# A change to a kernel

A Trainium2 kernel in raw Bass. Each change is traced through the code before it is run; then its result is given, and at the end why.

## The inputs

From the reference program:

~~~python
kernel_name = 'mk_recurrent_d1_jaxref_r4_831326'
_drawn_inputs = setup_inputs
def setup_inputs(seed: int=0):
    np.random.seed(seed)
    _w = jnp.asarray
    def _L0_attn_setup():
        import jax, jax.numpy as jnp
        import numpy as np
        from math import sqrt
        EMBED_DIM = 256
        NUM_HEADS = 16
        HEAD_DIM = EMBED_DIM // NUM_HEADS
        CAUSAL = True
        key = jax.random.key(seed)
        ks = jax.random.split(key, 5)
        B, S, E = (2, 512, EMBED_DIM)
        x = jax.random.normal(ks[0], (B, S, E), dtype=jnp.float32)
        scale = 1.0 / sqrt(E)
        Wq = jax.random.normal(ks[1], (E, E), dtype=jnp.float32) * scale
        Wk = jax.random.normal(ks[2], (E, E), dtype=jnp.float32) * scale
        Wv = jax.random.normal(ks[3], (E, E), dtype=jnp.float32) * scale
        Wo = jax.random.normal(ks[4], (E, E), dtype=jnp.float32) * scale
        return {'x': x, 'Wq': Wq, 'Wk': Wk, 'Wv': Wv, 'Wo': Wo}
    _L0_attn_in = _L0_attn_setup()
    def _L0_ffn_setup():
        import jax, jax.numpy as jnp
        import numpy as np
        DIM = 256
        HIDDEN = 768
        SCALE = 1.0 / 127.0
        def _dequant(w_int, dtype):
            return w_int.astype(dtype) * jnp.asarray(SCALE, dtype)
        key = jax.random.key(seed)
        k_x, k_g, k_u, k_d = jax.random.split(key, 4)
        x = jax.random.normal(k_x, (4, 512, DIM), dtype=jnp.float32)
        w_gate = jax.random.randint(k_g, (HIDDEN, DIM), -127, 128, dtype=jnp.int32)
        w_up = jax.random.randint(k_u, (HIDDEN, DIM), -127, 128, dtype=jnp.int32)
        w_down = jax.random.randint(k_d, (DIM, HIDDEN), -127, 128, dtype=jnp.int32)
        return {'x': x, 'w_gate': w_gate, 'w_up': w_up, 'w_down': w_down}
    _L0_ffn_in = _L0_ffn_setup()
    _d = {'L0_attn_x': _L0_attn_in['x'], 'L0_attn_Wq': _L0_attn_in['Wq'], 'L0_attn_Wk': _L0_attn_in['Wk'], 'L0_attn_Wv': _L0_attn_in['Wv'], 'L0_attn_Wo': _L0_attn_in['Wo'], 'L0_ffn_w_gate': _L0_ffn_in['w_gate'], 'L0_ffn_w_up': _L0_ffn_in['w_up'], 'L0_ffn_w_down': _L0_ffn_in['w_down']}
    _x0 = _d['L0_attn_x']
    _d['L0_attn_x'] = jax.random.normal(jax.random.fold_in(jax.random.key(seed), 1), (16, 512, 256), dtype=_x0.dtype)
    del _x0
    return _d
def setup_inputs(seed=0):
    import zlib
    import numpy as np
    out = dict(_drawn_inputs(seed))
    spreads = {}
    factors = {}
    for name, (base, spread) in spreads.items():
        noise = np.random.default_rng([zlib.crc32(name.encode()), seed]).standard_normal(out[name].shape)
        drawn = base * np.exp(spread * noise) if base else spread * noise
        out[name] = jnp.asarray(drawn.astype(out[name].dtype))
    for name, factor in factors.items():
        out[name] = (out[name] * factor).astype(out[name].dtype)
    return out
~~~

## The kernel

This version passes the check below. Parts that the changes do not touch are left out, as marked.

~~~python
import concourse.bass as bass
from concourse import mybir
from contextlib import ExitStack
FP32, F32R, BF16, INT32 = mybir.dt.float32, mybir.dt.float32r, mybir.dt.bfloat16, mybir.dt.int32
ACT = mybir.ActivationFunctionType
ALU = mybir.AluOpType
AX = mybir.AxisListType
P = 128
B, S, E = 16, 512, 256
LOOPS = (B - 3) // 2
H = 16
D = E // H
F = 768
KT = E // P
FT = F // P
TT = S // P
PAIRS = H // 2
HALF = 2 * P
STACK = 64
MROW = STACK - 2
VW = D + 1
SCALE_W = 1.0 / 127.0
SCALE_S = 1.0 / D ** 0.5
EPS = 1e-5
MASKED = -3.0e38
COUNT = dict(
    f_tr=1, f_qk=4, f_v=2, f_gu=FT, f_dn=2, f_op=2, f_mt=2, f_sm=22, f_st=20, f_pv=12,
    d_ln=3, d_rs=1, d_rc=2, d_xn=1, d_xh=1, d_xl=1, d_qh=4, d_ql=4, d_v=2, d_t=FT, d_a=FT, d_h=FT,
    d_hh=FT, d_hl=FT, d_t2=2, d_g=2, d_y=2, d_fin=2, d_nmh=2, d_nml=2, d_sm=22, d_ex=20,
    d_mk=20, d_ov=4, d_on=2, d_oh=2, d_ol=2)
MAXIMA = [(i, range(j, j + together)) for first in (0, PAIRS // 2) for i, together in ((0, 4), (1, 2), (2, 1), (3, 1))
          for j in range(first, first + PAIRS // 2, together)]
PIECES = [[(0, 0, 0)], [(1, 0, 0)], [(0, 1, 0), (0, 3, 384)], [(1, 1, 0), (1, 3, 384)], [(0, 2, 0), (1, 2, 256)]]
RELEASED = dict(tr="d_xl", qk="d_ql", v="d_v", gu="d_h", dn="d_g", op="d_y", mt="d_nml", sm="d_sm", st="d_ex")
WIDTH = dict(tr=2, qk=1, v=1, gu=2, dn=1, op=1, mt=1, sm=2, st=2)
FILL = dict(tr=.5, qk=1.4, v=1.4, gu=1.9, dn=2.8, op=1.4, mt=.1, sm=.2, st=.3, pv=.9, mk=.2)
HELD = dict(tr=2.5, qk=1.2, v=.8, gu=3., dn=1.5, op=1., mt=1., sm=1.6, st=1.3)
RING = 7
def one(kind, ahead, *ks):
    return [(kind, ahead, k) for k in ks]
def beats():
    maxima = {0: one("sm", 0, 17), 1: one("sm", 0, 18), 2: one("sm", 0, 19, 20), 3: one("sm", 0, 21), 4: [],
              5: one("sm", 1, 0), 6: one("sm", 1, 1, 2), 7: one("sm", 1, 3, 4), 8: one("sm", 1, 5), 9: one("sm", 1, 6),
              10: one("sm", 1, 7, 8), 11: one("sm", 1, 9, 10), 12: one("sm", 1, 11), 13: one("sm", 1, 12),
              14: one("sm", 1, 13, 14), 15: one("sm", 1, 15, 16)}
    halved = {0: one("ga", 0, 5), 1: one("hs", 0, 5), 6: one("ga", 1, 0) + one("hs", 1, 0), 8: one("ga", 1, 1) + one("hs", 1, 1),
              10: one("ga", 1, 2) + one("hs", 1, 2), 13: one("ga", 1, 3) + one("hs", 1, 3), 14: one("ga", 1, 4) + one("hs", 1, 4)}
    fill = {0: one("tr", 1, 0) + one("qk", 1, 0) + one("ld", 2, 0) + one("xr", -1, 0),
            1: one("qk", 1, 1) + one("ls", 1, 0) + one("od", -1, 1),
            2: one("ls", 1, 1) + one("or", -1, 1) + one("qk", 1, 2),
            3: one("ls", 1, 2) + one("ob", -1, 1) + one("dn", 0, 1),
            4: one("mt", 0, 1) + one("qk", 1, 3) + one("on", -1, 1),
            5: one("os", -1, 1) + one("ls", 1, 3) + one("gu", 1, 0),
            6: one("op", -1, 0),
            7: one("gu", 1, 1),
            8: one("od", 0, 0) + one("op", -1, 1) + one("v", 1, 0) + one("la", 2, 0),
            9: one("or", 0, 0) + one("gu", 1, 2),
            10: one("ob", 0, 0) + one("v", 1, 1),
            11: one("on", 0, 0) + one("dn", 1, 0),
            12: one("os", 0, 0) + one("mt", 1, 0) + one("gu", 1, 3),
            13: one("lb", 2, 0) + one("gu", 1, 4),
            14: [],
            15: one("gu", 1, 5)}
    units = []
    for n in range(16):
        g, r = divmod(n, 4)
        units += one("st", 0, *[5 * g + u for u in ((0, 1), (2, 3), (4,), ())[r]]) + maxima[n]
        units += one("pv", 0, 3 * g + r - 1) if r else []
        units += [u for u in halved.get(n, []) if u[0] == "ga"]
        units += [("mk", ahead, k) for _, ahead, k in maxima[n]]
        units += [u for u in halved.get(n, []) if u[0] == "hs"] + fill[n]
    return units
def banked(units):
    free, out = [0.] * RING, []
    for now in range(3):
        free, out, held, now = [max(0., t - 100.) for t in free], [], {}, 0.
        for kind, ahead, k in units:
            if kind in WIDTH:
                w = WIDTH[kind]
                spots = range(0, RING - 1, 2) if w == 2 else (6, 4, 5, 2, 3, 0, 1)
                at = min(spots, key=lambda n: max([now] + free[n:n + w]))
                held[kind, k] = banks = tuple(range(at, at + w))
                now = max([now] + free[at:at + w]) + FILL[kind]
                free[at:at + w] = [now + HELD[kind]] * w
            else:
                banks = held.get((dict(mk="sm", ga="gu").get(kind), k), ())
                now += FILL.get(kind, 0.)
            out.append((kind, ahead, k, banks))
        free = [t - now + 100. for t in free]
    return [(kind, ahead, k, banks or held.get((dict(ga="gu").get(kind), k), ())) for kind, ahead, k, banks in out]
PERIOD = banked(beats())
def schedule(last=True, current=True, following=True, after_next=True):
    kept = {-1: last, 0: current, 1: following, 2: after_next}
    return [u for u in PERIOD if kept[u[1]]]
def build(nc, x, wqT, wkT, wvT, woT, wgT, wuT, wdT, out, scratch_o, scratch_r):
    with ExitStack() as ctx:
        def sb(name, shape, dt=FP32):
            return ctx.enter_context(nc.sbuf_tensor(name, shape, dt))
        def sem(name):
            return ctx.enter_context(nc.semaphore(name))
        W = {w: [sb(f"w{w}_{part}", [P, k, n]) for part in ("hi", "lo")]
             for w, k, n in (("k", KT, E), ("q", KT, E), ("v", KT, E), ("g", KT, F), ("u", KT, F), ("d", FT, E), ("o", KT, E))}
        XR = sb("x_again", [P, TT, E])
        XIN = sb("x_in", [P, TT, E])
        XN = sb("xn", [P, TT, E])
        STATS = sb("stats", [P, TT, 6])
        MV = sb("mv", [P, TT, 2])
        VAR = sb("var", [P, TT])
        RSTD = sb("rstd", [P, TT])
        MINUS_HALF = sb("minus_half", [P, TT])
        XT = [sb(f"xt_{part}", [P, KT, S]) for part in ("hi", "lo")]
        QKP = [sb(f"qk_{part}", [P, 2, S]) for part in ("hi", "lo")]
        QS = [sb(f"q_stack{i}", [P, PAIRS, S]) for i in range(2)]
        KS = [sb(f"k_stack{i}", [P, PAIRS, S]) for i in range(2)]
        V = [sb(f"v{i}", [P, TT, H, VW]) for i in range(2)]
        MX = sb("row_max", [P, 2, P])
        NM = [sb(f"neg_max_{part}", [64, P]) for part in ("hi", "lo")]
        PR = sb("probs", [P, 4, 2, 512])
        O = sb("o", [P, 2, S])
        OC = sb("o_compact", [P, S])
        SUMS = sb("sums", [64, 64])
        RSUMS = sb("sum_reciprocals", [64, 64])
        RDEN = sb("o_reciprocals", [P, S])
        OT = [sb(f"o_{part}", [P, KT, S]) for part in ("hi", "lo")]
        T = sb("tanh", [P, 2, 2 * HALF])
        HF = sb("h", [P, 2, 2 * HALF])
        HT = [sb(f"h_{part}", [P, FT, HALF]) for part in ("hi", "lo")]
        T2 = sb("tanh_out", [P, 2 * E])
        GATES = sb("gates", [P, 2, TT, E])
        G = [GATES[:, i, :, :] for i in range(2)]
        Y = sb("y", [P, 2 * E])
        LOW = sb("low_parts", [P, 4])
        LOW1 = sb("low_parts_all", [1, 1])
        FLAG = sb("low_parts_used", [1, 1], INT32)
        IDF = sb("identity", [P, P])
        IDB = sb("identity_bf16", [P, P], BF16)
        MASK = sb("causal_mask", [P, 4, P], BF16)
        ZERO = sb("zeros", [P, 512], BF16)
        PS = ctx.enter_context(nc.psum_tensor("bank", [P, RING, 512], FP32))
        PVB = ctx.enter_context(nc.psum_tensor("values", [P, 512], FP32))
# ... lines 141 to 143 left out
        s_w = {w: sem(f"s_w{w}") for w in W}
        c_wf, c_wh, c_wl = sem("c_wf"), sem("c_wh"), sem("c_wl")
        s_xr, s_sum, s_rst = sem("s_xr"), sem("s_sum"), sem("s_rst")
        s_x, s_out = sem("s_x"), sem("s_out")
        s_m = [sem(f"s_m{i}") for i in range(2)]
        s_stack = [sem(f"s_stack{i}") for i in range(4)]
        s_ost = [sem(f"s_ost{i}") for i in range(2)]
        s_oc = [sem(f"s_oc{i}") for i in range(2)]
        def r(ap):
            return ap.bitcast(F32R)
        def both(banks):
            return PS[:, banks[0]:banks[0] + 2, :]
        def nth(name, beta, k):
            return beta * COUNT[name] + k + 1
        def wait(e, s, value, apart=False):
            if isinstance(value, int) and value <= 0:
                return
            e.wait_ge(s, value)
            if (apart or e is nc.sync) and not isinstance(value, int):
                e.sem_inc(s_passed, 1)
        def after(e, name, beta, k, apart=False):
            wait(e, sems[name], nth(name, beta, k), apart)
        def signal(ins, name):
            ins.then_inc(sems[name], 1)
# ... lines 168 to 172 left out
        def weights_split(e, beta, w):
            if isinstance(beta, int) and beta == 0:
                wait(e, c_wl, ORDER.index(w) + 1)
        short = [False]
        def u_ld(en, e, beta, par, k, banks, prev):
            if en == "sp":
                after(e, "d_xn", beta - 1, 0)
                e.dma_start(XIN[:], x[beta].rearrange("(t p) e -> p t e", p=P)).then_inc(s_x, 16)
        def u_xr(en, e, beta, par, k, banks, prev):
            if en == "sp":
                wait(e, s_out, 32 * beta)
                e.dma_start(XR[:], x[beta].rearrange("(t p) e -> p t e", p=P)).then_inc(s_xr, 16)
        def u_la(en, e, beta, par, k, banks, prev):
            if en == "dve":
                wait(e, s_x, 16 * (beta + 1))
                for t in range(TT):
                    last = e.bn_stats(STATS[:, t, :], XIN[:, t, :])
# ... lines 190 to 199 left out
        def u_lb(en, e, beta, par, k, banks, prev):
            if en == "dve":
                after(e, "d_rs", beta, 0)
                after(e, "f_tr", beta - 1, 0)
                for t in range(TT):
                    last = e.tensor_scalar(XN[:, t, :], XIN[:, t, :], MV[:, t, 0:1], RSTD[:, t:t + 1],
                                           ALU.subtract, ALU.mult)
                signal(last, "d_xn")
        def u_tr(en, e, beta, par, k, banks, prev):
            if en == "pe":
                after(e, "d_xn", beta, 0)
                prev(e)
                for kt in range(KT):
                    for t in range(TT):
                        last = e.transpose(PS[:, banks[kt], t * P:(t + 1) * P], XN[:, t, kt * P:(kt + 1) * P], IDF[:])
                signal(last, "f_tr")
            elif en == "act":
                after(e, "f_tr", beta, 0)
                signal(e.activation(r(XT[0][:]), both(banks), ACT.Copy), "d_xh")
            elif en == "dve":
                after(e, "d_xh", beta, 0)
                signal(e.tensor_tensor(r(XT[1][:]), both(banks), XT[0][:], ALU.subtract), "d_xl")
        def u_qk(en, e, beta, par, k, banks, prev):
            w, m, slot = "kqkq"[k], k // 2, k % 2
            if en == "pe":
                after(e, "d_xl", beta, 0)
                weights_split(e, beta, w)
                prev(e)
                for t in range(KT):
                    last = parts_product(PS[:, banks[0], :], [part[:, t, m * P:(m + 1) * P] for part in W[w]],
                                         [part[:, t, :] for part in XT], t == 0, t == KT - 1)
                signal(last, "f_qk")
            elif en == "act":
                after(e, "f_qk", beta, k)
                wait(e, s_stack[(k + 2) % 4], 96 * (beta + m))
                signal(e.activation(r(QKP[0][:, slot, :]), PS[:, banks[0], :], ACT.Copy), "d_qh")
            elif en == "dve":
                after(e, "d_qh", beta, k)
                signal(e.tensor_tensor(r(QKP[1][:, slot, :]), PS[:, banks[0], :], QKP[0][:, slot, :], ALU.subtract), "d_ql")
        def u_ls(en, e, beta, par, k, banks, prev):
            if en == "sp":
                m, slot = k // 2, k % 2
                after(e, "d_ql", beta, k)
                half = slice(m * PAIRS // 2, (m + 1) * PAIRS // 2)
                stack, order = ((KS[par], (0, 0, 1)), (QS[par], (0, 1, 0)))[slot]
                for n, part in enumerate(order):
                    for parity in range(2):
                        at = 64 * parity + D * n
                        e.dma_start(stack[at:at + D, half, :], QKP[part][64 * parity:64 * parity + 64, slot, :])\
                         .then_inc(s_stack[k], 16)
        def u_v(en, e, beta, par, k, banks, prev):
            if en == "pe":
                weights_split(e, beta, "v")
                prev(e)
                for j in range(2):
                    t = 2 * k + j
                    for kt in range(KT):
                        last = parts_product(PS[:, banks[0], j * E:(j + 1) * E], [part[:, kt, t * P:(t + 1) * P] for part in XT],
                                             [part[:, kt, :] for part in W["v"]], kt == 0, kt == KT - 1)
                signal(last, "f_v")
            elif en == "act":
                after(e, "f_v", beta, k)
                signal(e.activation(V[par][:, 2 * k:2 * k + 2, :, 0:D].rearrange("p t h d -> p (t h) d"),
                                    PS[:, banks[0], :].rearrange("p (h d) -> p h d", d=D), ACT.Copy), "d_v")
        def u_gu(en, e, beta, par, k, banks, prev):
            half, pair = divmod(k, FT // 2)
            if en == "pe":
# ... lines 267 to 273 left out
                                                 [part[:, kt, f * P:(f + 1) * P] for part in W[w]],
                                                 [part[:, kt, half * HALF:(half + 1) * HALF] for part in XT],
                                                 kt == 0, kt == KT - 1, ((0, 0), (0, 1), (1, 0))[:2 if short[0] else 3])
                signal(last, "f_gu")
            elif en == "act":
                after(e, "f_gu", beta, k)
                after(e, "d_h", beta, k - 2)
                signal(e.activation(T[:, k % 2, :], PS[:, banks[0], :], ACT.Tanh, scale=0.5 * SCALE_W), "d_t")
        def u_ga(en, e, beta, par, k, banks, prev):
            slot = k % 2
            if en == "dve":
                after(e, "d_t", beta, k)
                signal(e.scalar_tensor_tensor(out=T[:, slot, :], in0=T[:, slot, :], scalar=1.0, in1=PS[:, banks[0], :],
                                              op0=ALU.add, op1=ALU.mult), "d_a")
                after(e, "d_a", beta, k)
                after(e, "d_hl", beta, k - 2)
                signal(e.scalar_tensor_tensor(out=HF[:, slot, :], in0=PS[:, banks[1], :], scalar=0.5 * SCALE_W * SCALE_W,
                                              in1=T[:, slot, :], op0=ALU.mult, op1=ALU.mult), "d_h")
        def u_hs(en, e, beta, par, k, banks, prev):
            f, slot = 2 * (k % (FT // 2)), k % 2
            if en == "act":
# ... lines 295 to 299 left out
                after(e, "d_hh", beta, k)
                signal(e.tensor_tensor(r(HT[1][:, f:f + 2, :]).rearrange("p f s -> p (f s)"), HF[:, slot, :],
                                       HT[0][:, f:f + 2, :].rearrange("p f s -> p (f s)"), ALU.subtract), "d_hl")
        def u_dn(en, e, beta, par, k, banks, prev):
            if en == "pe":
                after(e, "d_hl", beta, FT // 2 * (k + 1) - 1)
                weights_split(e, beta, "d")
                prev(e)
                for j in range(2):
                    for f in range(FT):
                        last = parts_product(PS[:, banks[0], j * E:(j + 1) * E], [part[:, f, j * P:(j + 1) * P] for part in HT],
                                             [part[:, f, :] for part in W["d"]], f == 0, f == FT - 1,
                                             ((0, 0), (1, 0), (0, 1))[:2 if short[0] else 3])
                signal(last, "f_dn")
            elif en == "act":
                after(e, "f_dn", beta, k)
                after(e, "d_g", beta, k - 1)
                signal(e.activation(T2[:], PS[:, banks[0], :], ACT.Tanh, scale=0.5 * SCALE_W), "d_t2")
            elif en == "dve":
                after(e, "d_t2", beta, k)
                signal(e.scalar_tensor_tensor(out=G[par][:, 2 * k:2 * k + 2, :].rearrange("p t e -> p (t e)"), in0=T2[:],
                                              scalar=1.0, in1=PS[:, banks[0], :], op0=ALU.add, op1=ALU.mult), "d_g")
        def u_sm(en, e, beta, par, k, banks, prev):
            i, pairs = MAXIMA[k]
            keys, half = P * (i + 1), k // (len(MAXIMA) // 2)
            if en == "pe":
                if k % (len(MAXIMA) // 2) == 0:
                    for which in range(2):
                        wait(e, s_stack[2 * half + which], 96 * (beta + 1))
                prev(e)
                for j, pair in enumerate(pairs):
                    for parity, n in enumerate(banks):
                        low = 64 * parity
                        nc.tensor.matmul(PS[:, n, j * keys:(j + 1) * keys],
                                         r(QS[par][low:low + MROW, pair, i * P:(i + 1) * P]),
                                         r(KS[par][low:low + MROW, pair, 0:keys]), start=j == 0, stop=False,
                                         skip_group_check=True)
        def u_mk(en, e, beta, par, k, banks, prev):
            i, pairs = MAXIMA[k]
            keys, n, half = P * (i + 1), len(pairs), k // (len(MAXIMA) // 2)
            if en == "pe":
                for m in banks:
                    scores = PS[:, m, 0:n * keys].rearrange("p (n t) -> p n t", n=n)
                    last = nc.tensor.matmul(scores[:, :, i * P:keys], IDB[:], MASK[:, 0:n, :], start=False, stop=True,
                                            skip_group_check=True)
                signal(last, "f_sm")
            elif en == "dve":
                after(e, "f_sm", beta, k)
                at = pairs[0] % (PAIRS // 2)
                rows = MX[:, half, 32 * half:32 * half + 32].rearrange("p (b n i) -> p b n i", b=2, i=TT)[:, :, at:at + n, i]
                scores = PS[:, banks[0]:banks[0] + 2, 0:n * keys].rearrange("p b (n t) -> p b n t", n=n)
                signal(e.tensor_reduce(rows, scores, axis=AX.X, op=ALU.max), "d_sm")
        def u_mt(en, e, beta, par, k, banks, prev):
# ... lines 353 to 355 left out
                signal(e.transpose(PS[:, banks[0], 0:P], MX[:, k, :], IDF[:]), "f_mt")
            elif en == "act":
                after(e, "f_mt", beta, k)
                wait(e, s_m[k], 64 * beta)
                signal(e.activation(r(NM[0][half, :]), PS[half, banks[0], 0:P], ACT.Copy, scale=-1.0), "d_nmh")
            elif en == "dve":
                after(e, "d_nmh", beta, k)
                signal(e.scalar_tensor_tensor(out=r(NM[1][half, :]), in0=PS[half, banks[0], 0:P], scalar=-1.0, in1=NM[0][half, :],
                                              op0=ALU.mult, op1=ALU.subtract), "d_nml")
            elif en == "sp":
                after(e, "d_nml", beta, k)
                for parity in range(2):
                    for part in range(2):
                        row = 64 * parity + MROW + part
                        e.dma_start(QS[par][row:row + 1, 4 * k:4 * k + 4, :].rearrange("o a (i s) -> o (a i) s", i=TT),
                                    NM[part][32 * k + 16 * parity:32 * k + 16 * parity + 16, :]).then_inc(s_m[k], 16)
        def u_st(en, e, beta, par, k, banks, prev):
            g, kind = divmod(k, len(PIECES))
            if en == "pe":
                if k % 10 == 0:
                    wait(e, s_m[k // 10], 64 * (beta + 1))
                prev(e)
                for cp, j, at in PIECES[kind]:
                    for parity, n in enumerate(banks):
                        low, pair, w = 64 * parity, 2 * g + cp, S - j * P
                        last = nc.tensor.matmul(PS[:, n, at:at + w], r(KS[par][low:low + STACK, pair, j * P:(j + 1) * P]),
                                                r(QS[par][low:low + STACK, pair, j * P:S]), start=True, stop=True)
                signal(last, "f_st")
            elif en == "act":
                before, kind_before = divmod(k - 4, len(PIECES))
                after(e, "f_pv", beta, 3 * before + kind_before // 2)
                after(e, "f_st", beta, k)
                signal(e.activation(PR[:, k % 4, :, :], both(banks), ACT.Exp, scale=SCALE_S), "d_ex")
            elif en == "pool":
                after(e, "d_ex", beta, k, apart=True)
                for starts in (((0, 2, 512),), ((0, 2, 512),), ((0, 2, 512), (384, 2, 512)),
                               ((0, 2, 512), (384, 2, 512)), ((0, 4, 256),))[kind]:
                    at, many, apart = starts
                    diag = PR[:, k % 4, :, :].rearrange("p b s -> p (b s)").rearrange("p (m s) -> p m s", s=apart)[:, :, at:at + P]
                    last = e.affine_select(out=diag, in_=diag, compare_op=ALU.is_ge, fill=0.0, base=0,
                                           pattern=[[0, many], [1, P]], channel_multiplier=-1)
                signal(last, "d_mk")
# ... lines 398 to 422 left out
        def heads8(k):
            return scratch_o[k * 2 * P:(k + 1) * 2 * P, :].rearrange("(h r) s -> h r s", r=32)
# ... lines 425 to 438 left out
        def u_ob(en, e, beta, par, k, banks, prev):
            if en == "sp":
                wait(e, s_rst, 32 * beta + 16 * (k + 1))
                e.dma_start(RDEN[:], scratch_r[k].rearrange("h (o s) -> h o s", o=1).to_broadcast([8, D, S])).then_inc(s_oc[k], 16)
        def u_on(en, e, beta, par, k, banks, prev):
            if en == "pool":
                wait(e, s_oc[k], 32 * (beta + 1))
                signal(e.tensor_tensor(OC[:], OC[:], RDEN[:], ALU.mult), "d_on")
        def u_os(en, e, beta, par, k, banks, prev):
            if en == "act":
                after(e, "d_on", beta, k)
# ... lines 450 to 453 left out
        def u_op(en, e, beta, par, k, banks, prev):
# ... lines 455 to 462 left out
                signal(last, "f_op")
            elif en == "dve":
                after(e, "f_op", beta, k)
                after(e, "d_fin", beta, k - 1)
                signal(e.scalar_tensor_tensor(out=Y[:], in0=PS[:, banks[0], :], scalar=0.5 * SCALE_W,
                                              in1=G[par][:, 2 * k:2 * k + 2, :].rearrange("p t e -> p (t e)"),
                                              op0=ALU.mult, op1=ALU.mult), "d_y")
            elif en == "pool":
                after(e, "d_y", beta, k)
                if k == 0:
                    wait(e, s_xr, 16 * (beta + 1))
                rows = XR[:, 2 * k:2 * k + 2, :].rearrange("p t e -> p (t e)")
                signal(e.tensor_tensor(rows, Y[:], rows, ALU.add), "d_fin")
            elif en == "sp":
                after(e, "d_fin", beta, k)
                e.dma_start(out[beta].rearrange("(t p) e -> p t e", p=P)[:, 2 * k:2 * k + 2, :],
                            XR[:, 2 * k:2 * k + 2, :]).then_inc(s_out, 16)
        def u_wt(en, e, beta, par, k, banks, prev):
            w, src, stage, free = WEIGHTS[k]
            if en == "sp":
                wait(e, c_wl, free)
                dst = stage if src.dtype == FP32 else stage.bitcast(INT32)
                e.dma_start(dst.rearrange("p (t n) -> p t n", t=src.shape[0] // P),
                            src.rearrange("(t p) n -> p t n", p=P)).then_inc(s_w[w], 16)
            elif en == "act":
                if src.dtype == FP32:
                    e.wait_ge(s_w[w], 16)
                else:
                    e.wait_ge(c_wf, "gud".index(w) + 1)
                e.activation(r(W[w][0][:]).rearrange("p t n -> p (t n)"), stage, ACT.Copy).then_inc(c_wh, 1)
            elif en == "dve":
                e.wait_ge(s_w[w], 16)
# ... lines 495 to 497 left out
                e.tensor_tensor(r(W[w][1][:]).rearrange("p t n -> p (t n)"), stage,
                                W[w][0][:].rearrange("p t n -> p (t n)"), ALU.subtract).then_inc(c_wl, 1)
        def u_fl(en, e, beta, par, k, banks, prev):
            if en == "dve" and k == 0:
                e.wait_ge(c_wl, len(W))
# ... lines 503 to 507 left out
            elif en == "dve":
                e.wait_ge(s_flag, 5)
                e.tensor_reduce(LOW1[:], PVB[0:1, 0:P], axis=AX.X, op=ALU.max).then_inc(s_flag, 1)
                e.wait_ge(s_flag, 6)
                e.tensor_scalar(FLAG[:], LOW1[:], 0.0, None, ALU.is_gt).then_inc(s_flag, 1)
            elif en == "pe" and k == 1:
                e.wait_ge(s_flag, 4)
                e.transpose(PVB[0:1, 0:P], LOW[:, 3:4], IDF[:]).then_inc(s_flag, 1)
        UNIT = dict(wt=u_wt, ld=u_ld, xr=u_xr, la=u_la, lb=u_lb, tr=u_tr, qk=u_qk, ls=u_ls, v=u_v, gu=u_gu, ga=u_ga, hs=u_hs,
                    fl=u_fl, dn=u_dn, sm=u_sm, mk=u_mk, mt=u_mt, st=u_st, pv=u_pv, od=u_od, ob=u_ob, on=u_on, os=u_os, op=u_op)
        UNIT["or"] = u_or
        def step(en, e, b, parity, units, users):
            for kind, ahead, k, banks in units:
                def prev(e, *also, banks=banks, ahead=ahead):
                    latest = {u[0]: u for u in sorted([users[n] for n in banks if n in users] + [(kind, ahead, k) for kind, k in also])}
                    for last, last_ahead, last_k in latest.values():
                        after(e, RELEASED[last], b + last_ahead, last_k)
                UNIT[kind](en, e, b + ahead, (parity + ahead) % 2, k, banks, prev)
                if kind in RELEASED:
                    users.update((n, (kind, ahead, k)) for n in banks)
            return {n: (kind, ahead - 1, k) for n, (kind, ahead, k) in users.items()}
        stage_p = PR[:].rearrange("p a b c -> p (a b c)")
        stage_g = GATES[:].rearrange("p a t e -> p (a t e)")
        WEIGHTS = [
# ... lines 532 to 534 left out
        ORDER = [w for w, *_ in WEIGHTS]
        def first_step(en, e):
            for kind in ("ld", "la", "lb"):
                UNIT[kind](en, e, 0, 0, 0, (), None)
            if en == "pool":
                for v in V:
                    e.memset(v[:], 1.0).then_inc(s_const, 1)
                for i in range(2):
                    e.memset(KS[i][:], 1.0).then_inc(s_const, 1)
                    e.memset(QS[i][:], 0.0).then_inc(s_const, 1)
                e.memset(MX[:], 0.0).then_inc(s_const, 1)
            for k in ((0, 1, 2, 3, 4, 5) if en == "sp" else (0, 1)):
                u_wt(en, e, 0, 0, k, (), None)
            if en == "sp":
                e.wait_ge(s_const, 14)
            units = schedule(last=False, current=False)
            at = {(kind, k): i for i, (kind, _, k, _) in enumerate(units)}
            before = {at["mk", 0]: ("wt", ()), at["gu", 0]: ("wt", (2, 3)), at["v", 0]: ("wt", (4, 5)), at["dn", 0]: ("wt", (6,)), at["mt", 0]: ("fl", (0,))}
            users, start = {}, 0
            for i in sorted(before):
                users = step(en, e, -1, 1, units[start:i], users)
                users = {n: (kind, ahead + 1, k) for n, (kind, ahead, k) in users.items()}
# ... lines 557 to 580 left out
        def run(en, e):
            users = first_step(en, e)
            if en == "sp":
                e.wait_ge(s_const, 15)
            if en in ("act", "sp"):
                wait(e, c_wl, len(W))
            if en != "pe":
                later_steps(en, e, users)
                return
            e.wait_ge(s_const, 15)
            e.wait_ge(s_flag, 7)
            large = e.value_load(FLAG[0:1, 0:1], min_val=0, max_val=1)
            with e.If(large):
                short[0] = False
                later_steps(en, e, dict(users))
            with e.Else():
                short[0] = True
                later_steps(en, e, dict(users))
        block = ctx.enter_context(nc.Block())
        @block.gpsimd
        def _(e):
            e.memset(IDF[:], 0.0).then_inc(s_const, 1)
            e.memset(IDB[:], 0.0).then_inc(s_const, 1)
            e.memset(MASK[:], 0.0).then_inc(s_const, 1)
            e.memset(ZERO[:], 0.0).then_inc(s_const, 1)
            e.memset(MINUS_HALF[:], -0.5).then_inc(s_const, 1)
            e.wait_ge(s_const, 5)
            for m in (IDF, IDB):
                e.affine_select(out=m[:], in_=m[:], compare_op=ALU.not_equal, fill=1.0, base=0,
                                pattern=[[-1, P]], channel_multiplier=1).then_inc(s_const, 1)
            e.affine_select(out=MASK[:], in_=MASK[:], compare_op=ALU.is_ge, fill=MASKED, base=0,
                            pattern=[[0, 4], [-1, P]], channel_multiplier=1).then_inc(s_const, 1)
            run("pool", e)
        @block.sync
        def _(e):
            run("sp", e)
            e.wait_ge(s_out, 32 * B)
        @block.scalar
        def _(e):
            run("act", e)
        @block.vector
        def _(e):
            run("dve", e)
        @block.tensor
        def _(e):
            e.wait_ge(s_const, 8)
            nc.tensor.matmul(PVB[:], ZERO[:, 0:P], ZERO[:], start=True, stop=True).then_inc(s_fixed, 1)
            run("pe", e)
_IN = [("x", "L0_attn_x"), ("wqT", "L0_attn_Wq"), ("wkT", "L0_attn_Wk"), ("wvT", "L0_attn_Wv"), ("woT", "L0_attn_Wo"),
       ("wgT", "L0_ffn_w_gate"), ("wuT", "L0_ffn_w_up"), ("wdT", "L0_ffn_w_down")]
def kernel(**inputs):
# ... lines 632 to 636 left out
    for name, source in _IN:
# ... lines 638 to 643 left out
        args.append(nc.dram_tensor(name, a.shape, mybir.dt.from_np(a.dtype), kind="ExternalInput").ap())
    out = nc.dram_tensor("out", [B, S, E], FP32, kind="ExternalOutput").ap()
    scratch_o = nc.dram_tensor("scratch_o", [H * 32, S], FP32).ap()
    scratch_r = nc.dram_tensor("scratch_r", [KT, 8, S], FP32).ap()
# ... lines 648 to 651 left out
~~~

## The check

Each version is built for the chip and then run in the instruction-level simulator with its race detector on. The run must end, and the outputs must be finite and agree with the reference within bounds. A version can fail by a data race, a semaphore race, a deadlock, NaN or inf, wrong values, a read of memory that it has not written, or a refusal by the build. The simulator fills memory that was never written with NaN and refuses most reads of bytes that still belong to an earlier tile.

## Change 1, to the kernel above

~~~diff
--- before.py
+++ after.py
@@ -17,14 +17,14 @@
 PAIRS = H // 2
 HALF = 2 * P
 STACK = 64
-MROW = STACK - 2
+MROW = 3
 VW = D + 1
 SCALE_W = 1.0 / 127.0
 SCALE_S = 1.0 / D ** 0.5
 EPS = 1e-5
 MASKED = -3.0e38
 COUNT = dict(
-    f_tr=1, f_qk=4, f_v=2, f_gu=FT, f_dn=2, f_op=2, f_mt=2, f_sm=22, f_st=20, f_pv=12,
+    f_tr=1, f_qk=4, f_v=2, f_gg=FT, f_gu=FT, f_dn=2, f_op=2, f_mt=2, f_sm=22, f_st=20, f_pv=12,
     d_ln=3, d_rs=1, d_rc=2, d_xn=1, d_xh=1, d_xl=1, d_qh=4, d_ql=4, d_v=2, d_t=FT, d_a=FT, d_h=FT,
     d_hh=FT, d_hl=FT, d_t2=2, d_g=2, d_y=2, d_fin=2, d_nmh=2, d_nml=2, d_sm=22, d_ex=20,
     d_mk=20, d_ov=4, d_on=2, d_oh=2, d_ol=2)
@@ -43,32 +43,29 @@
               5: one("sm", 1, 0), 6: one("sm", 1, 1, 2), 7: one("sm", 1, 3, 4), 8: one("sm", 1, 5), 9: one("sm", 1, 6),
               10: one("sm", 1, 7, 8), 11: one("sm", 1, 9, 10), 12: one("sm", 1, 11), 13: one("sm", 1, 12),
               14: one("sm", 1, 13, 14), 15: one("sm", 1, 15, 16)}
-    halved = {0: one("ga", 0, 5), 1: one("hs", 0, 5), 6: one("ga", 1, 0) + one("hs", 1, 0), 8: one("ga", 1, 1) + one("hs", 1, 1),
-              10: one("ga", 1, 2) + one("hs", 1, 2), 13: one("ga", 1, 3) + one("hs", 1, 3), 14: one("ga", 1, 4) + one("hs", 1, 4)}
-    fill = {0: one("tr", 1, 0) + one("qk", 1, 0) + one("ld", 2, 0) + one("xr", -1, 0),
-            1: one("qk", 1, 1) + one("ls", 1, 0) + one("od", -1, 1),
-            2: one("ls", 1, 1) + one("or", -1, 1) + one("qk", 1, 2),
-            3: one("ls", 1, 2) + one("ob", -1, 1) + one("dn", 0, 1),
-            4: one("mt", 0, 1) + one("qk", 1, 3) + one("on", -1, 1),
-            5: one("os", -1, 1) + one("ls", 1, 3) + one("gu", 1, 0),
-            6: one("op", -1, 0),
-            7: one("gu", 1, 1),
-            8: one("od", 0, 0) + one("op", -1, 1) + one("v", 1, 0) + one("la", 2, 0),
+    halved = {0: one("hs", 0, 5), 6: one("hs", 1, 0), 8: one("hs", 1, 1), 10: one("hs", 1, 2), 14: one("hs", 1, 3), 15: one("hs", 1, 4)}
+    fill = {0: one("qk", 1, 0) + one("ld", 2, 0) + one("xr", -1, 0),
+            1: one("od", -1, 1) + one("ls", 1, 0) + one("qk", 1, 1),
+            2: one("or", -1, 1) + one("ls", 1, 1) + one("qk", 1, 2),
+            3: one("ls", 1, 2) + one("qk", 1, 3) + one("ob", -1, 1),
+            4: one("mt", 0, 1) + one("dn", 0, 1) + one("ls", 1, 3),
+            5: one("gu", 1, 0),
+            6: one("on", -1, 1) + one("v", 1, 0),
+            7: one("os", -1, 1) + one("gu", 1, 1) + one("la", 2, 0),
+            8: one("od", 0, 0) + one("op", -1, 0),
             9: one("or", 0, 0) + one("gu", 1, 2),
-            10: one("ob", 0, 0) + one("v", 1, 1),
-            11: one("on", 0, 0) + one("dn", 1, 0),
-            12: one("os", 0, 0) + one("mt", 1, 0) + one("gu", 1, 3),
-            13: one("lb", 2, 0) + one("gu", 1, 4),
-            14: [],
-            15: one("gu", 1, 5)}
+            10: one("ob", 0, 0) + one("lb", 2, 0) + one("op", -1, 1),
+            11: one("v", 1, 1),
+            12: one("mt", 1, 0) + one("on", 0, 0) + one("dn", 1, 0),
+            13: one("gu", 1, 3),
+            14: one("os", 0, 0) + one("gu", 1, 4),
+            15: one("zr", 0, 0) + one("gu", 1, 5) + one("tr", 2, 0)}
     units = []
     for n in range(16):
         g, r = divmod(n, 4)
         units += one("st", 0, *[5 * g + u for u in ((0, 1), (2, 3), (4,), ())[r]]) + maxima[n]
         units += one("pv", 0, 3 * g + r - 1) if r else []
-        units += [u for u in halved.get(n, []) if u[0] == "ga"]
-        units += [("mk", ahead, k) for _, ahead, k in maxima[n]]
-        units += [u for u in halved.get(n, []) if u[0] == "hs"] + fill[n]
+        units += [("mk", ahead, k) for _, ahead, k in maxima[n]] + halved.get(n, []) + fill[n]
     return units
 def banked(units):
     free, out = [0.] * RING, []
@@ -83,11 +80,11 @@
                 now = max([now] + free[at:at + w]) + FILL[kind]
                 free[at:at + w] = [now + HELD[kind]] * w
             else:
-                banks = held.get((dict(mk="sm", ga="gu").get(kind), k), ())
+                banks = held.get((dict(mk="sm").get(kind), k), ())
                 now += FILL.get(kind, 0.)
             out.append((kind, ahead, k, banks))
         free = [t - now + 100. for t in free]
-    return [(kind, ahead, k, banks or held.get((dict(ga="gu").get(kind), k), ())) for kind, ahead, k, banks in out]
+    return out
 PERIOD = banked(beats())
 def schedule(last=True, current=True, following=True, after_next=True):
     kept = {-1: last, 0: current, 1: following, 2: after_next}
@@ -102,14 +99,13 @@
              for w, k, n in (("k", KT, E), ("q", KT, E), ("v", KT, E), ("g", KT, F), ("u", KT, F), ("d", FT, E), ("o", KT, E))}
         XR = sb("x_again", [P, TT, E])
         XIN = sb("x_in", [P, TT, E])
-        XN = sb("xn", [P, TT, E])
         STATS = sb("stats", [P, TT, 6])
         MV = sb("mv", [P, TT, 2])
         VAR = sb("var", [P, TT])
         RSTD = sb("rstd", [P, TT])
         MINUS_HALF = sb("minus_half", [P, TT])
         XT = [sb(f"xt_{part}", [P, KT, S]) for part in ("hi", "lo")]
-        QKP = [sb(f"qk_{part}", [P, 2, S]) for part in ("hi", "lo")]
+        QKP = [sb(f"qk_{part}", [P, 4, S]) for part in ("hi", "lo")]
         QS = [sb(f"q_stack{i}", [P, PAIRS, S]) for i in range(2)]
         KS = [sb(f"k_stack{i}", [P, PAIRS, S]) for i in range(2)]
         V = [sb(f"v{i}", [P, TT, H, VW]) for i in range(2)]
@@ -125,10 +121,7 @@
         T = sb("tanh", [P, 2, 2 * HALF])
         HF = sb("h", [P, 2, 2 * HALF])
         HT = [sb(f"h_{part}", [P, FT, HALF]) for part in ("hi", "lo")]
-        T2 = sb("tanh_out", [P, 2 * E])
         GATES = sb("gates", [P, 2, TT, E])
-        G = [GATES[:, i, :, :] for i in range(2)]
-        Y = sb("y", [P, 2 * E])
         LOW = sb("low_parts", [P, 4])
         LOW1 = sb("low_parts_all", [1, 1])
         FLAG = sb("low_parts_used", [1, 1], INT32)
@@ -144,7 +137,7 @@
         s_w = {w: sem(f"s_w{w}") for w in W}
         c_wf, c_wh, c_wl = sem("c_wf"), sem("c_wh"), sem("c_wl")
         s_xr, s_sum, s_rst = sem("s_xr"), sem("s_sum"), sem("s_rst")
-        s_x, s_out = sem("s_x"), sem("s_out")
+        s_x, s_out, s_zero = sem("s_x"), sem("s_out"), sem("s_zero")
         s_m = [sem(f"s_m{i}") for i in range(2)]
         s_stack = [sem(f"s_stack{i}") for i in range(4)]
         s_ost = [sem(f"s_ost{i}") for i in range(2)]
@@ -176,7 +169,7 @@
         short = [False]
         def u_ld(en, e, beta, par, k, banks, prev):
             if en == "sp":
-                after(e, "d_xn", beta - 1, 0)
+                after(e, "f_tr", beta - 1, 0)
                 e.dma_start(XIN[:], x[beta].rearrange("(t p) e -> p t e", p=P)).then_inc(s_x, 16)
         def u_xr(en, e, beta, par, k, banks, prev):
             if en == "sp":
@@ -200,9 +193,8 @@
         def u_lb(en, e, beta, par, k, banks, prev):
             if en == "dve":
                 after(e, "d_rs", beta, 0)
-                after(e, "f_tr", beta - 1, 0)
                 for t in range(TT):
-                    last = e.tensor_scalar(XN[:, t, :], XIN[:, t, :], MV[:, t, 0:1], RSTD[:, t:t + 1],
+                    last = e.tensor_scalar(XIN[:, t, :], XIN[:, t, :], MV[:, t, 0:1], RSTD[:, t:t + 1],
                                            ALU.subtract, ALU.mult)
                 signal(last, "d_xn")
         def u_tr(en, e, beta, par, k, banks, prev):
@@ -211,7 +203,7 @@
                 prev(e)
                 for kt in range(KT):
                     for t in range(TT):
-                        last = e.transpose(PS[:, banks[kt], t * P:(t + 1) * P], XN[:, t, kt * P:(kt + 1) * P], IDF[:])
+                        last = e.transpose(PS[:, banks[kt], t * P:(t + 1) * P], XIN[:, t, kt * P:(kt + 1) * P], IDF[:])
                 signal(last, "f_tr")
             elif en == "act":
                 after(e, "f_tr", beta, 0)
@@ -220,7 +212,7 @@
                 after(e, "d_xh", beta, 0)
                 signal(e.tensor_tensor(r(XT[1][:]), both(banks), XT[0][:], ALU.subtract), "d_xl")
         def u_qk(en, e, beta, par, k, banks, prev):
-            w, m, slot = "kqkq"[k], k // 2, k % 2
+            w, m = "kqkq"[k], k // 2
             if en == "pe":
                 after(e, "d_xl", beta, 0)
                 weights_split(e, beta, w)
@@ -231,22 +223,19 @@
                 signal(last, "f_qk")
             elif en == "act":
                 after(e, "f_qk", beta, k)
-                wait(e, s_stack[(k + 2) % 4], 96 * (beta + m))
-                signal(e.activation(r(QKP[0][:, slot, :]), PS[:, banks[0], :], ACT.Copy), "d_qh")
+                wait(e, s_stack[k], 48 * beta)
+                signal(e.activation(r(QKP[0][:, k, :]), PS[:, banks[0], :], ACT.Copy), "d_qh")
             elif en == "dve":
                 after(e, "d_qh", beta, k)
-                signal(e.tensor_tensor(r(QKP[1][:, slot, :]), PS[:, banks[0], :], QKP[0][:, slot, :], ALU.subtract), "d_ql")
+                signal(e.tensor_tensor(r(QKP[1][:, k, :]), PS[:, banks[0], :], QKP[0][:, k, :], ALU.subtract), "d_ql")
         def u_ls(en, e, beta, par, k, banks, prev):
             if en == "sp":
-                m, slot = k // 2, k % 2
+                m = k // 2
                 after(e, "d_ql", beta, k)
                 half = slice(m * PAIRS // 2, (m + 1) * PAIRS // 2)
-                stack, order = ((KS[par], (0, 0, 1)), (QS[par], (0, 1, 0)))[slot]
+                stack, order = ((KS[par], (0, 0, 1)), (QS[par], (0, 1, 0)))[k % 2]
                 for n, part in enumerate(order):
-                    for parity in range(2):
-                        at = 64 * parity + D * n
-                        e.dma_start(stack[at:at + D, half, :], QKP[part][64 * parity:64 * parity + 64, slot, :])\
-                         .then_inc(s_stack[k], 16)
+                    e.dma_start(stack[n:P:4, half, :], QKP[part][:, k, :]).then_inc(s_stack[k], 16)
         def u_v(en, e, beta, par, k, banks, prev):
             if en == "pe":
                 weights_split(e, beta, "v")
@@ -274,17 +263,17 @@
                                                  [part[:, kt, f * P:(f + 1) * P] for part in W[w]],
                                                  [part[:, kt, half * HALF:(half + 1) * HALF] for part in XT],
                                                  kt == 0, kt == KT - 1, ((0, 0), (0, 1), (1, 0))[:2 if short[0] else 3])
-                signal(last, "f_gu")
-            elif en == "act":
-                after(e, "f_gu", beta, k)
+                    signal(last, "f_gg" if w == "g" else "f_gu")
+            elif en == "act":
+                after(e, "f_gg", beta, k)
                 after(e, "d_h", beta, k - 2)
                 signal(e.activation(T[:, k % 2, :], PS[:, banks[0], :], ACT.Tanh, scale=0.5 * SCALE_W), "d_t")
-        def u_ga(en, e, beta, par, k, banks, prev):
-            slot = k % 2
-            if en == "dve":
+            elif en == "dve":
+                slot = k % 2
                 after(e, "d_t", beta, k)
                 signal(e.scalar_tensor_tensor(out=T[:, slot, :], in0=T[:, slot, :], scalar=1.0, in1=PS[:, banks[0], :],
                                               op0=ALU.add, op1=ALU.mult), "d_a")
+                after(e, "f_gu", beta, k)
                 after(e, "d_a", beta, k)
                 after(e, "d_hl", beta, k - 2)
                 signal(e.scalar_tensor_tensor(out=HF[:, slot, :], in0=PS[:, banks[1], :], scalar=0.5 * SCALE_W * SCALE_W,
@@ -300,6 +289,8 @@
                 after(e, "d_hh", beta, k)
                 signal(e.tensor_tensor(r(HT[1][:, f:f + 2, :]).rearrange("p f s -> p (f s)"), HF[:, slot, :],
                                        HT[0][:, f:f + 2, :].rearrange("p f s -> p (f s)"), ALU.subtract), "d_hl")
+        def gate(par, k):
+            return GATES[:, par, 2 * k:2 * k + 2, :].rearrange("p t e -> p (t e)")
         def u_dn(en, e, beta, par, k, banks, prev):
             if en == "pe":
                 after(e, "d_hl", beta, FT // 2 * (k + 1) - 1)
@@ -313,26 +304,28 @@
                 signal(last, "f_dn")
             elif en == "act":
                 after(e, "f_dn", beta, k)
-                after(e, "d_g", beta, k - 1)
-                signal(e.activation(T2[:], PS[:, banks[0], :], ACT.Tanh, scale=0.5 * SCALE_W), "d_t2")
+                after(e, "d_fin", beta - 2, k)
+                signal(e.activation(gate(par, k), PS[:, banks[0], :], ACT.Tanh, scale=0.5 * SCALE_W), "d_t2")
             elif en == "dve":
                 after(e, "d_t2", beta, k)
-                signal(e.scalar_tensor_tensor(out=G[par][:, 2 * k:2 * k + 2, :].rearrange("p t e -> p (t e)"), in0=T2[:],
-                                              scalar=1.0, in1=PS[:, banks[0], :], op0=ALU.add, op1=ALU.mult), "d_g")
+                signal(e.scalar_tensor_tensor(out=gate(par, k), in0=gate(par, k), scalar=1.0, in1=PS[:, banks[0], :],
+                                              op0=ALU.add, op1=ALU.mult), "d_g")
         def u_sm(en, e, beta, par, k, banks, prev):
             i, pairs = MAXIMA[k]
             keys, half = P * (i + 1), k // (len(MAXIMA) // 2)
             if en == "pe":
                 if k % (len(MAXIMA) // 2) == 0:
                     for which in range(2):
-                        wait(e, s_stack[2 * half + which], 96 * (beta + 1))
+                        wait(e, s_stack[2 * half + which], 48 * (beta + 1))
+                    if half == 0:
+                        wait(e, s_zero, 16 * (beta - 1))
                 prev(e)
                 for j, pair in enumerate(pairs):
                     for parity, n in enumerate(banks):
                         low = 64 * parity
                         nc.tensor.matmul(PS[:, n, j * keys:(j + 1) * keys],
-                                         r(QS[par][low:low + MROW, pair, i * P:(i + 1) * P]),
-                                         r(KS[par][low:low + MROW, pair, 0:keys]), start=j == 0, stop=False,
+                                         r(QS[par][low:low + STACK, pair, i * P:(i + 1) * P]),
+                                         r(KS[par][low:low + STACK, pair, 0:keys]), start=j == 0, stop=False,
                                          skip_group_check=True)
         def u_mk(en, e, beta, par, k, banks, prev):
             i, pairs = MAXIMA[k]
@@ -356,7 +349,7 @@
                 signal(e.transpose(PS[:, banks[0], 0:P], MX[:, k, :], IDF[:]), "f_mt")
             elif en == "act":
                 after(e, "f_mt", beta, k)
-                wait(e, s_m[k], 64 * beta)
+                wait(e, s_m[k], 32 * beta)
                 signal(e.activation(r(NM[0][half, :]), PS[half, banks[0], 0:P], ACT.Copy, scale=-1.0), "d_nmh")
             elif en == "dve":
                 after(e, "d_nmh", beta, k)
@@ -364,16 +357,20 @@
                                               op0=ALU.mult, op1=ALU.subtract), "d_nml")
             elif en == "sp":
                 after(e, "d_nml", beta, k)
-                for parity in range(2):
-                    for part in range(2):
-                        row = 64 * parity + MROW + part
-                        e.dma_start(QS[par][row:row + 1, 4 * k:4 * k + 4, :].rearrange("o a (i s) -> o (a i) s", i=TT),
-                                    NM[part][32 * k + 16 * parity:32 * k + 16 * parity + 16, :]).then_inc(s_m[k], 16)
+                for part in range(2):
+                    e.dma_start(QS[par][MROW + 32 * part:P:64, 4 * k:4 * k + 4, :].rearrange("o a (i s) -> o (a i) s", i=TT),
+                                NM[part][half, :]).then_inc(s_m[k], 16)
+        def u_zr(en, e, beta, par, k, banks, prev):
+            if en == "sp":
+                after(e, "f_st", beta, 19)
+                e.dma_start(QS[par][MROW:P:32, :, :].rearrange("p a (i s) -> p (a i) s", i=2),
+                            ZERO[0:4, :].bitcast(FP32).rearrange("p (o s) -> p o s", o=1).to_broadcast([4, 2 * PAIRS, 256]))\
+                 .then_inc(s_zero, 16)
         def u_st(en, e, beta, par, k, banks, prev):
             g, kind = divmod(k, len(PIECES))
             if en == "pe":
                 if k % 10 == 0:
-                    wait(e, s_m[k // 10], 64 * (beta + 1))
+                    wait(e, s_m[k // 10], 32 * (beta + 1))
                 prev(e)
                 for cp, j, at in PIECES[kind]:
                     for parity, n in enumerate(banks):
@@ -463,16 +460,14 @@
                 signal(last, "f_op")
             elif en == "dve":
                 after(e, "f_op", beta, k)
-                after(e, "d_fin", beta, k - 1)
-                signal(e.scalar_tensor_tensor(out=Y[:], in0=PS[:, banks[0], :], scalar=0.5 * SCALE_W,
-                                              in1=G[par][:, 2 * k:2 * k + 2, :].rearrange("p t e -> p (t e)"),
-                                              op0=ALU.mult, op1=ALU.mult), "d_y")
+                signal(e.scalar_tensor_tensor(out=gate(par, k), in0=PS[:, banks[0], :], scalar=0.5 * SCALE_W,
+                                              in1=gate(par, k), op0=ALU.mult, op1=ALU.mult), "d_y")
             elif en == "pool":
                 after(e, "d_y", beta, k)
                 if k == 0:
                     wait(e, s_xr, 16 * (beta + 1))
                 rows = XR[:, 2 * k:2 * k + 2, :].rearrange("p t e -> p (t e)")
-                signal(e.tensor_tensor(rows, Y[:], rows, ALU.add), "d_fin")
+                signal(e.tensor_tensor(rows, gate(par, k), rows, ALU.add), "d_fin")
             elif en == "sp":
                 after(e, "d_fin", beta, k)
                 e.dma_start(out[beta].rearrange("(t p) e -> p t e", p=P)[:, 2 * k:2 * k + 2, :],
@@ -513,8 +508,8 @@
             elif en == "pe" and k == 1:
                 e.wait_ge(s_flag, 4)
                 e.transpose(PVB[0:1, 0:P], LOW[:, 3:4], IDF[:]).then_inc(s_flag, 1)
-        UNIT = dict(wt=u_wt, ld=u_ld, xr=u_xr, la=u_la, lb=u_lb, tr=u_tr, qk=u_qk, ls=u_ls, v=u_v, gu=u_gu, ga=u_ga, hs=u_hs,
-                    fl=u_fl, dn=u_dn, sm=u_sm, mk=u_mk, mt=u_mt, st=u_st, pv=u_pv, od=u_od, ob=u_ob, on=u_on, os=u_os, op=u_op)
+        UNIT = dict(wt=u_wt, ld=u_ld, xr=u_xr, la=u_la, lb=u_lb, tr=u_tr, qk=u_qk, ls=u_ls, v=u_v, gu=u_gu, hs=u_hs,
+                    fl=u_fl, dn=u_dn, sm=u_sm, mk=u_mk, mt=u_mt, zr=u_zr, st=u_st, pv=u_pv, od=u_od, ob=u_ob, on=u_on, os=u_os, op=u_op)
         UNIT["or"] = u_or
         def step(en, e, b, parity, units, users):
             for kind, ahead, k, banks in units:
@@ -536,6 +531,8 @@
         def first_step(en, e):
             for kind in ("ld", "la", "lb"):
                 UNIT[kind](en, e, 0, 0, 0, (), None)
+            first = [banks for kind, _, _, banks in PERIOD if kind == "tr"][0]
+            u_tr(en, e, 0, 0, 0, first, lambda e: None)
             if en == "pool":
                 for v in V:
                     e.memset(v[:], 1.0).then_inc(s_const, 1)
@@ -549,8 +546,8 @@
                 e.wait_ge(s_const, 14)
             units = schedule(last=False, current=False)
             at = {(kind, k): i for i, (kind, _, k, _) in enumerate(units)}
-            before = {at["mk", 0]: ("wt", ()), at["gu", 0]: ("wt", (2, 3)), at["v", 0]: ("wt", (4, 5)), at["dn", 0]: ("wt", (6,)), at["mt", 0]: ("fl", (0,))}
-            users, start = {}, 0
+            before = {at["mk", 0]: ("wt", ()), at["gu", 0]: ("wt", (2, 3)), at["v", 0]: ("wt", (4, 5)), at["dn", 0]: ("wt", (6,)), at["gu", FT - 1]: ("fl", (0,))}
+            users, start = {n: ("tr", 1, 0) for n in first}, 0
             for i in sorted(before):
                 users = step(en, e, -1, 1, units[start:i], users)
                 users = {n: (kind, ahead + 1, k) for n, (kind, ahead, k) in users.items()}
@@ -615,6 +612,7 @@
         def _(e):
             run("sp", e)
             e.wait_ge(s_out, 32 * B)
+            e.wait_ge(s_zero, 16 * B)
         @block.scalar
         def _(e):
             run("act", e)
~~~

### Trace

**Step 1. The hunks, in order.**
- `MROW` goes from 62 to 3, and `COUNT` gains `f_gg`.
- `beats`: unit `ga` is gone, `zr` is new, and `tr` runs one period earlier (ahead 2, n=15). The `ga` bank lookup in `banked` goes too.
- Buffers: `XN`, `T2`, `Y` and `G` are removed. `QKP` grows to four slots, and `s_zero` is new.
- `ld`/`lb`/`tr`: normalisation in place in `XIN`.
- `qk`/`ls`: slot k, three DMAs per k into `stack[n:P:4]`, 48 per beta.
- `gu`: `f_gg` after the gate half, and the DVE work folded in.
- `dn`/`op`: work in place in `GATES`.
- `sm`: reads 64 rows and waits on `s_zero`. `mt`: two DMAs, 32 per beta. `zr`: zeroes the maximum rows.
- `first_step`: an early `u_tr`, seeded `users`, and `fl` moved. SP waits for `s_zero` at the end.

**Step 2. Space.** `XN` frees 8 KiB per partition, and `T2` and `Y` free 2 KiB each. `QKP` adds 2 parts × 2 slots × 2 KiB = 8 KiB. The total shrinks by 4 KiB.

**Step 3. Does the new stack layout keep the contraction?** The source partition was 64·parity + 4d + c, going to row 64·parity + 16n + d, pair c. Now `stack[n:P:4, half, :]` has 32 rows × 4 pairs. Source partition 4a + c reaches row 4a + n with a = 16·parity + d, so the row is 64·parity + 4d + n. K and Q use the same map, with the old part orders. Rows 3 mod 4 keep 1.0 in `KS` and 0.0 in `QS` from the memsets. The partition step is in dim 0, the only dim from which the Trainium skill (DMA: Bandwidth & Descriptors) says the DGE takes the partition. Shape and map hold.

**Step 4. `mt` destinations.** `QS[par][MROW + 32 * part:P:64, ...]` gives rows 3 and 67 for part 0, and 35 and 99 for part 1. The destination is [2, 16, 128] and the source `NM[part][half, :]` has 32 rows of 128. Source row 32k + 16·parity + 4a + i matches the old split. The matmul at low=0 meets rows 3 and 35; at low=64 it meets 67 and 99. Two DMAs make 32, as in `32 * (beta + 1)`.

**Step 5. `sm` now reads rows 3 and 35. Are they zero?** For betas 0 and 1 they hold memset zeros, and SP's `e.wait_ge(s_const, 14)` covers them before any `ls` starts; `sm` waits for `ls`. For beta=2, `QS[0]` held beta 0's maxima. `zr(0)` waits for `f_st(0,19)` and writes rows 3, 35, 67, 99: 4 × 16 × 256 fp32, the whole row of 8 × 512. Its source is `ZERO[0:4]`, 512 bf16 = 256 fp32, memset before. `sm(2,0)` waits 16·(2−1) = 16, exactly `zr(0)`. For beta=15 it waits 224, the fourteen zeroings 0 to 13.

**Step 6. Can another `zr` satisfy that wait?** `zr(beta-1)` needs `f_st(beta-1,19)`, issued at n=14 of period beta−1. `sm(beta,0)` is at n=5 of that period, earlier on PE. So the later increment cannot exist until that wait has passed. The final 16·B matches sixteen current periods, although `later_steps` is partly left out.

**Step 7. `mt` against `sm` on the same rows.** `mt(beta,0)` writes pairs 0 to 3 at n=12, after `sm` 0 to 10 and their `d_sm`. `sm` 11 to 21 read pairs 4 to 7. `mt(beta,1)` follows `sm` 21. The front of `u_mt` is partly left out, but `f_mt` transposes `MX`, which those maxima fill. `st` k=10 waits for `s_m[1]`, so `f_st(…,19)` puts `zr` after both `mt` writes.

**Step 8. `XIN` in place.** `ld(beta)` overwrites `XIN` after `f_tr(beta-1)`, which follows `d_xn(beta-1)`. `tr(beta-1)` sits at n=15 of the period before that `ld`, so the wait has a producer. `lb` waits for `d_rs` of its own beta, after the statistics. Nothing else printed reads `XIN`.

**Step 9. Does early `tr` overwrite `XT` still in use?** At n=15 the order is `zr`, `gu` 5, `tr`. `qk`, `v` and `gu` of the preceding beta are all issued earlier on PE, and the Trainium skill (TensorE: Matmul & The Clock Gate) states that MATMULs start and complete in program order. ACT writes `XT[0]` after `f_tr`, and DVE writes `XT[1]` after `d_xh`. In the first step `tr(0)` follows `lb(0)`, PE has waited for `s_const` 8, and `users` names `("tr", 1, 0)`, hence `d_xl` of beta 0 at b=−1.

**Step 10. `QKP` reuse.** ACT waits `s_stack[k]` ≥ 48·beta before writing slot k: 0, then 48, then 720 at beta 15. DVE follows `d_qh`. `ls(beta+1,k)` cannot precede that wait, so counts never mix.

**Step 11. `gu` split.** Part of `u_gu` is left out. The signal sits one loop level in, and one `f_gg` and one `f_gu` per k match the counts of 6 if w is that outer loop; its header is unprinted. ACT reads bank 0 while PE fills bank 1, a different bank. DVE takes bank 0 after `d_t` and bank 1 after `f_gu`. Does DVE stall on a later unit? `gu` k needs `d_hl(k-2)`: `hs` 0 at n=6 before `gu` 2 at n=9, `hs` 2 at 10 before `gu` 4, and `hs` 3 at n=14 before `gu` 5. It does not.

**Step 12. `GATES` reuse.** `dn(beta,k)` on ACT waits for `d_fin(beta-2,k)`. Pool issues that at n=8 or 10 of period beta−1, before `dn` 0 at n=12 and `dn` 1 at n=4 of the next period. Pool reads after `d_y`, so Tanh is ordered after every old access. For betas 0 and 1 the value is ≤ 0 and skipped. Staging also uses `GATES`: `f_dn` lies behind `weights_split(e, beta, "d")`, but the `WEIGHTS` table is left out, so its position cannot be verified.

**Step 13. Schedule.** `fl(0)` waits for all seven splits, and `wt` 6 comes before `dn` 0 at n=12. `fl` moved to `gu` 5 at n=15, so it is behind its producer. `sm` pairs release at `mk`: at n=10, after `gu` 2, `st` 14 takes one slot, `sm` 7 the second, and `sm` 8 returns to `st`'s slot (about 1.6 against 2.1 and 3.0). No unit waits for an unissued `mk` there, and n=15 leaves two free pairs.

**Step 14. Forecast.** No fault follows from the printed lines. The riskiest new access is the 64-row `QS` read in `sm`, closed by `wait(e, s_zero, 16 * (beta - 1))`. Residual risk lies in the unseen `gu` loop and the staging table. The version is expected to pass.

Verdict before the run: it passes the check (chance of passing: 84 in 100).

### Result

The version passed the check. It also gave the right result on a Trainium2 chip.

## Why change 1 passed

A near version failed with a semaphore race:

~~~text
SemaphoreRace: The program ends on core 0 but no engine of the core is ordered after these semaphore increments. Wait for each on core 0 before the program ends (a plain Pool drain also waits for Pool's own DMAs):
  semaphore $157 s_zero: SP (I-1196) (incremented it to 240), SP (I-1237) (incremented it to 256)
~~~

From that version to this one:

~~~diff
--- before.py
+++ after.py
@@ -613,4 +613,5 @@
             run("sp", e)
             e.wait_ge(s_out, 32 * B)
+            e.wait_ge(s_zero, 16 * B)
         @block.scalar
         def _(e):
~~~

The new risk is `s_zero`. `sm` now contracts 64 rows, so rows 3 and 35, or 67 and 99, must be zero again before `QS[par]` is reused. `u_zr` clears them after `f_st(beta,19)`, and `wait(e, s_zero, 16 * (beta - 1))` holds the first `sm` of a beta behind that.

For beta 2 to 15 these waits run from 16 to 224, so they cover the zeroings of beta 0 to 13. The zeroings of beta 14 and 15 raise the semaphore to 240 and 256, and no `sm` follows to wait for them.

The near version differs only by lacking `e.wait_ge(s_zero, 16 * B)`. Its message names exactly these two, "incremented it to 240" and "incremented it to 256". The deciding rule comes from the message: some engine of the core must be ordered after every DMA's increment before the program ends. With B = 16 the added wait is for 256, which needs both DMAs complete, so it orders 240 too.

Mid-run counts cannot mix: `zr(beta-1)` needs `f_st(beta-1,19)`, which PE issues after the `s_zero` wait of `sm(beta,0)`.

The trace in hindsight. The forecast was right. Steps 5 and 6 decided it: 224 is the last `sm` wait, and the final wait for 256 covers the sixteen zeroings. The trace matched that total without stating that 240 and 256 have no other wait.

Step 2 is false: "`XN` frees 8 KiB per partition" should be 4 × 256 × 4 bytes = 4 KiB, and "The total shrinks by 4 KiB" should be no change, 8 KiB freed against 8 KiB added.

Steps 4, 6, 7, 11 and 12 touched left-out lines, and step 13's free pairs rested on bank placements not worked out on the page. The pass settles, for the simulator, the doubts about the `gu` loop, the staging in `GATES` and the schedule.

To carry over. When a change adds a DMA semaphore whose consumer waits lag by some iterations, list the increments after the last such wait and check that an engine waits for their full total before the program ends.
